# A change to a kernel

A Trainium2 kernel in raw Bass. Each change is traced through the code before it is run; then its result is given, and at the end why.

## The inputs

The reference program's inputs, by name, type and shape:

~~~text
L0_attn_hidden_states: float32 [2, 512, 512]
L0_attn_in_proj_w: float32 [18560, 512]
L0_attn_conv_w: float32 [10240, 1, 4]
L0_attn_conv_b: float32 [10240]
L0_attn_dt_bias: float32 [128]
L0_attn_A_log: float32 [128]
L0_attn_D: float32 [128]
L0_attn_norm_weight: float32 [8192]
L0_attn_out_proj_w: float32 [512, 8192]
L0_ffn_W: float32 [512, 512]
L0_ffn_b: float32 [512]
L0_ffn_A: float32 [64, 512]
L0_ffn_B: float32 [512, 64]
L0_ffn_gate_w: float32 [4, 512]
L0_ffn_gate_b: float32 [4]
~~~

## The kernel

This version passes the check below. Parts that the changes do not touch are left out, as marked.

~~~python
from contextlib import ExitStack
import numpy as np
import concourse.bass as bass
from concourse import mybir
F32 = mybir.dt.float32
F32R = mybir.dt.float32r
ALU = mybir.AluOpType
ACT = mybir.ActivationFunctionType
AXX = mybir.AxisListType.X
P = 128
NB, L, HID = 2, 512, 512
HEADS, HD, STATE, GROUPS, TAPS = 128, 64, 128, 8, 4
INTER = HEADS * HD
GN = GROUPS * STATE
KT = HID // P
NJ = L // P
STEPS = INTER // P
PER_GROUP = STEPS // GROUPS
EPS = 1e-5
RANKS = (8, 16, 32, 64)
MAXR = RANKS[-1]
NR = len(RANKS)
AG = MAXR + NR
# ... lines 24 to 43 stand in the diff
    with ExitStack() as ctx:
        def sb(name, shape, dt=F32):
            return ctx.enter_context(nc.sbuf_tensor(name, shape, dt))
        def sem(name):
            return ctx.enter_context(nc.semaphore(name))
        cs_dram = nc.dram_tensor("cs_rows", [NB, HEADS, L], F32, kind="Internal").ap()
        ident = sb("ident", [P, P])
# ... lines 51 to 55 left out
        w_b_sb = sb("w_b_sb", [MAXR, HID])
        b_row = sb("b_row", [P, HID])
        bg_row = sb("bg_row", [P, NR])
        minus_half = sb("minus_half", [P, NJ])
        xTh = sb("xTh", [P, KT, L], F32R)
        xTl = sb("xTl", [P, KT, L], F32R)
# ... lines 62 to 67 stand in the diff
        raw_o = sb("raw_o", [P, 2, HID])
        wn = sb("wn", [P, HID])
        woh = sb("woh", [P, 2, HID], F32R)
        wol = sb("wol", [P, 2, HID], F32R)
        cs_row = sb("cs_row", [P, 2, 2, L])
        mt = sb("mt", [P, 2, 2, TRIW])
        st = sb("st", [P, 2, 2, NJ, 2])
        stp = sb("stp", [P, 2, NPAR])
        hb = sb("hb", [P, 2, L + TAPS - 1])
        cv = sb("cv", [P, 2, L])
        th = sb("th", [P, 2, L])
# ... lines 79 to 85 left out
        xl = sb("xl", [P, 2, L], F32R)
        sq = sb("sq", [P, 2, L])
# ... lines 88 to 97 stand in the diff
        stats = sb("stats", [P, NJ, 6])
        mv = sb("mv", [P, NJ, 2])
        ve = sb("ve", [P, NJ])
        rstd = sb("rstd", [P, NJ])
        ag = sb("ag", [P, NJ, AG])
        sc = sb("sc", [P, NJ, NR])
        smax = sb("smax", [P, NJ])
        eq = sb("eq", [P, NJ, NR])
# ... lines 106 to 108 left out
        pr = sb("pr", [P, NJ, NR])
        psel = sb("psel", [P, NJ])
# ... lines 111 to 119 stand in the diff
            return ctx.enter_context(nc.psum_tensor(name, [P, L], F32))
        bo = [bank(f"bo{j}") for j in range(NJ)]
        bh, bg, bt, by = bank("bh"), bank("bg"), bank("bt"), bank("by")
# ... lines 123 to 125 left out
        ld_x, ld_pw = sem("ld_x"), sem("ld_pw")
        ld_raw = [sem(f"ld_raw{i}") for i in range(2)]
        ld_rawo = [sem(f"ld_rawo{i}") for i in range(2)]
        ld_cs = [sem(f"ld_cs{i}") for i in range(2)]
        st_cs, st_out = sem("st_cs"), sem("st_out")
        pv, pa, pp, pe_ = sem("pro_dve"), sem("pro_act"), sem("pro_pool"), sem("pro_pe")
        a_hev, a_th, a_tg, a_ex, a_xh, a_sq, a_wh, a_g = (sem(n) for n in (
# ... lines 133 to 140 stand in the diff
            return n * per + (CR + (per if k is None else k))
        def landed(n, u):
            return n * 8 + (16 - 8 * u)
        def apart(eng):
            eng.sem_inc(waited, 1)
        def start(eng, sems):
            for s in sems:
                eng.sem_inc(s, CR)
        def slots(eng, b, slot, group_end):
            last = b * GROUPS + (GROUPS - 1)
            for m in (-2, -1, 0, 1):
                slot(b, m, m % 2, m, (m - 2) % PER_GROUP, b * GROUPS, False)
            with eng.Fori(0, GROUPS - 1) as r:
                for u in range(2):
                    slot(b, r * PER_GROUP + (2 + u), u, 2, u, b * GROUPS + r, u == 0)
                with eng.Fori(1, PER_GROUP // 2) as q:
                    for u in range(2):
                        slot(b, r * PER_GROUP + q * 2 + (2 + u), u, 2, q * 2 + u, b * GROUPS + r, False)
                group_end(b, b * GROUPS + r, 1)
            for m in range(STEPS + 2 - PER_GROUP, STEPS + 2):
                slot(b, m, m % 2, m, (m - 2) % PER_GROUP, last, m == STEPS + 2 - PER_GROUP)
            group_end(b, last, 0)
        def no_end(b, g, more):
            pass
# ... lines 165 to 182 stand in the diff
            sp.dma_start(b_row[:, :], b_ffn.unsqueeze(0).broadcast_to([P, HID])).then_inc(ld_const, 16)
            sp.dma_start(bg_row[:, :], b_gate.unsqueeze(0).broadcast_to([P, NR])).then_inc(ld_const, 16)
            def load_pair(b, n, par_, src):
                sp.wait_ge(p_wl, did(b * LOADS + (n - 2)))
                sp.dma_start(raw[:, par_, :], src).then_inc(ld_raw[par_], 16)
            def group_slot(b, g, u, at):
                if at + 1 < GROUPS:
                    load_pair(b, g + 1, (u + 1) % 2, w_bc[bass.ds(g + 1, 1)].rearrange("a p c -> p (a c)"))
            def slot(b, m, u, at, kk, grp, first):
                if has(at, 2):
                    load_pair(b, m + (2 + GROUPS), u, w_step[bass.ds(m + 2, 1)].rearrange("a p c -> p (a c)"))
                if has(at, 0):
                    sp.wait_ge(p_wol, did(b * STEPS + (m - 2)))
                    sp.dma_start(raw_o[:, u, :],
                                 w_out[bass.ds(m, 1)].rearrange("a p c -> p (a c)")).then_inc(ld_rawo[u], 16)
                if has(at, 1):
                    sp.wait_ge(v_d, did(b * STEPS + (m - 1), 2))
                    sp.dma_start(
                        cs_row[:, (u + 1) % 2, :, :].rearrange("p h l -> p (h l)"),
# ... lines 202 to 209 stand in the diff
                sp.dma_start(raw_o[:, 0, :], w_dt).then_inc(ld_pw, 16)
                sp.dma_start(raw_o[:, 1, 0:KT * AG], w_ag).then_inc(ld_pw, 16)
                groups(sp, b, group_slot)
                sp.wait_ge(pv, b * PRO_DVE + PRO_DVE_CS)
                sp.dma_start(cs_dram[bass.ds(b, 1)].rearrange("a h l -> h (a l)"), csT).then_inc(st_cs, 16)
# ... lines 215 to 221 stand in the diff
        @block.scalar
        def _(act):
# ... lines 224 to 226 left out
            def split_hi(b, n, u):
                act.wait_ge(ld_raw[u], landed(b * LOADS + n, u))
                act.activation(wh[:, u, :], raw[:, u, :], ACT.Copy).then_inc(a_wh, 1)
            def evacuate(b, un, u, src):
                act.wait_ge(v_tap, did(b * UNITS + (un - 2), 3))
                act.activation(hb[:, u, TAPS - 1:], src[:, :], ACT.Copy).then_inc(a_hev, 1)
            def tanh_conv(b, un, u):
                act.wait_ge(v_tap, did(b * UNITS + un, 3))
# ... lines 235 to 240 stand in the diff
                    act.wait_ge(t_c, did(b * GROUPS + g))
                    evacuate(b, g * 2 + 1, 1, bg)
                if 1 <= at:
                    act.wait_ge(t_gm, did(b * GROUPS + (g - 1)))
                    for j in range(NJ - 1):
                        e = act.activation(gt[:, bass.ds(g - 1, 1), OFF[j] + P:OFF[j] + TRI[j]]
                                           .rearrange("p a c -> p (a c)"),
                                           bo[j][:, P:TRI[j]], ACT.Copy, scale=0.25)
                    e.then_inc(a_g, 1)
# ... lines 250 to 270 stand in the diff
                    act.wait_ge(t_out, did(b * STEPS + (m - 3)))
                    act.activation(xh[:, 1 - u, :], xg[:, 1 - u, :], ACT.Copy).then_inc(a_xh, 1)
                if has(at, 0):
                    act.wait_ge(t_g, did(b * STEPS + m))
                    act.wait_ge(v_sg, did(b * STEPS + (m - 1)))
                    act.activation(tg[:, :], bg[:, :], ACT.Tanh, scale=0.5).then_inc(a_tg, 1)
                if has(at, -1):
                    act.wait_ge(p_sqa, did(b * STEPS + (m - 3)))
                    act.activation(sq[:, 1 - u, :], xg[:, 1 - u, :], ACT.Square).then_inc(a_sq, 1)
                if has(at, 2):
                    if at >= 0:
                        act.wait_ge(t_g, did(b * STEPS + m))
# ... lines 283 to 290 stand in the diff
                e.then_inc(pa, 1)
# ... lines 292 to 300 stand in the diff
                act.activation(ex[:, :, :], sc[:, :, :], ACT.Exp).then_inc(pa, 1)
                groups(act, b, group_slot)
                slots(act, b, slot, no_end)
        @block.gpsimd
        def _(pool):
# ... lines 306 to 319 left out
            def split_lo(b, n, u):
                pool.wait_ge(a_wh, did(b * LOADS + n))
                pool.tensor_tensor(wl[:, u, :], raw[:, u, :], wh[:, u, :].bitcast(F32), ALU.subtract)\
                    .then_inc(p_wl, 1)
# ... lines 324 to 328 left out
            def first_tap(b, un, u):
                pool.wait_ge(a_hev, did(b * UNITS + un))
                pool.wait_ge(v_h2, did(b * UNITS + (un - 2)))
                pool.wait_ge(p_stp, did(b * UNITS + un))
                apart(pool)
# ... lines 334 to 347 stand in the diff
                    pool.wait_ge(ld_rawo[1 - u], landed(b * STEPS + (m - 1), 1 - u))
                    pool.wait_ge(p_wol, did(b * STEPS + (m - 2)))
# ... lines 350 to 364 left out
                if has(at, -1):
                    pool.wait_ge(a_xh, did(b * STEPS + (m - 1)))
                    pool.tensor_tensor(xl[:, 1 - u, :], xg[:, 1 - u, :], xh[:, 1 - u, :].bitcast(F32),
                                       ALU.subtract).then_inc(p_xl, 1)
# ... lines 369 to 413 stand in the diff
            pe.wait_ge(const_ok, CONST)
            def three(dst, lhs, rhs, stop=True):
                pairs = [(lhs[a], rhs[c]) for a, c in ((0, 0), (0, 1), (1, 0))]
                for n, (a, c) in enumerate(pairs):
                    for k in range(KT):
                        mm = pe.matmul(dst, a(k), c(k), start=(n == 0 and k == 0),
                                       stop=(stop and n == 2 and k == KT - 1))
                return mm
            def weights(w, u, kind):
                return lambda k: w[:, u, (kind * KT + k) * P:(kind * KT + k + 1) * P]
            def tokens(t, j=None):
                return lambda k: t[:, k, :] if j is None else t[:, k, P * j:P * (j + 1)]
            def project(dst, u, kind):
                return three(dst[:, :], (weights(wh, u, kind), weights(wl, u, kind)), (tokens(xTh), tokens(xTl)))
            def group_slot(b, g, u, at):
                if 0 <= at < GROUPS:
                    pe.wait_ge(p_wl, did(b * LOADS + g))
# ... lines 431 to 441 stand in the diff
                    pe.wait_ge(v_g, did(b * GROUPS + (g - 2)))
                    for j in range(NJ):
# ... lines 444 to 449 stand in the diff
                    pe.wait_ge(p_wl, did(b * LOADS + (m + GROUPS)))
                    pe.wait_ge(a_hev, did(b * UNITS + (m + (2 * GROUPS - 1))))
                    project(bh, u, 0).then_inc(t_hs, 1)
                if has(at, -1):
# ... lines 454 to 460 stand in the diff
                                           mt[:, v, h, OFF[j]:OFF[j] + TRI[j]], start=(j == 0),
                                           stop=(j == NJ - 1))
                    mm.then_inc(t_y, 1)
                if has(at, 0):
                    if at == 0:
                        pe.wait_ge(a_hev, did(b * UNITS + (2 * GROUPS - 1)))
                    pe.wait_ge(v_sg, did(b * STEPS + (m - 1)))
                    project(bg, u, 1).then_inc(t_g, 1)
                if has(at, -2):
# ... lines 470 to 479 stand in the diff
                    mm.then_inc(t_out, 1)
                if has(at, 0):
                    pe.wait_ge(v_h2, did(b * UNITS + (m + 2 * GROUPS)))
                    pe.wait_ge(v_x, did(b * STEPS + (m - 1)))
                    for j in range(NJ):
                        mm = pe.transpose(bt[:, P * j:P * (j + 1)], h2[:, u, P * j:P * (j + 1)], ident[:, :])
                    mm.then_inc(t_t, 1)
            def group_end(b, g, more):
                pe.wait_ge(p_sqa, did(g * PER_GROUP + (PER_GROUP - 1)))
                pe.wait_ge(v_y1, did(g * PER_GROUP + (PER_GROUP - 1 + more)))
                for j in range(NJ):
# ... lines 491 to 536 stand in the diff
                for k in range(TAPS - 1):
                    if k:
# ... lines 539 to 545 left out
            def group_slot(b, g, u, at):
# ... lines 547 to 549 left out
                if at >= 1:
                    dve.wait_ge(a_g, did(b * GROUPS + (g - 1)))
                    for j in range(NJ):
                        i = dve.scalar_tensor_tensor(
                            out=gt[:, bass.ds(g - 1, 1), OFF[j]:OFF[j] + P].rearrange("p a c -> p (a c)"),
                            in0=bo[j][:, 0:P], scalar=0.25, in1=causal[:, :], op0=ALU.mult, op1=ALU.mult)
                    i.then_inc(v_g, 1)
# ... lines 557 to 565 stand in the diff
                dve.wait_ge(a_ex, did(b * STEPS + m, 2, h + 1))
                dve.tensor_tensor(mt[:, u, h, :], mt[:, u, h, :],
                                  gt[:, bass.ds(kk, 1), :].rearrange("p a c -> p (a c)"),
                                  ALU.mult).then_inc(v_m, 1)
            def slot(b, m, u, at, kk, grp, first):
                v = 1 - u
# ... lines 572 to 584 stand in the diff
                    dve.scalar_tensor_tensor(out=y1[:, :], in0=h2[:, v, :], scalar=stp[:, v, 5:6], in1=by[:, :],
                                             op0=ALU.mult, op1=ALU.add).then_inc(v_y1, 1)
                    dve.wait_ge(v_y1, did(b * STEPS + (m - 1)))
                    dve.wait_ge(p_xl, did(b * STEPS + (m - 3)))
                    dve.wait_ge(a_sq, did(b * STEPS + (m - 3)))
                    dve.tensor_tensor(xg[:, v, :], y1[:, :], sg[:, v, :], ALU.mult).then_inc(v_xg, 1)
                if has(at, 0):
                    dve.wait_ge(t_t, did(b * STEPS + (m - 2)))
                    silu_conv(b, m + 2 * GROUPS, u)
                    dve.wait_ge(a_tg, did(b * STEPS + m))
# ... lines 595 to 617 stand in the diff
                    done[0] += 1
                    ins.then_inc(pv, 1)
# ... lines 620 to 628 stand in the diff
                    tick(dve.bn_aggr(mv[:, j, :], stats[:, j, :]))
# ... lines 630 to 638 stand in the diff
                for j in range(NJ):
                    link(dve.tensor_tensor(xTl[:, :, P * j:P * (j + 1)],
# ... lines 641 to 657 stand in the diff
                dve.wait_ge(p_st, did(b * STEPS - 1))
                link(dve.tensor_scalar(dv, bg[:, :], hp[:, 0:1], None, ALU.add))
# ... lines 660 to 665 stand in the diff
                link(dve.tensor_tensor(pr[:, :, :], ex[:, :, :], over_r(rse[:, :]), ALU.mult))
                link(dve.tensor_reduce(psel[:, :], pr[:, :, :], AXX, ALU.max))
# ... lines 668 to 688 left out
                link(dve.scalar_tensor_tensor(out=dw, in0=dh, scalar=2.0, in1=dm, op0=ALU.mult, op1=ALU.add))
                link(dve.tensor_scalar(dh, dw, nA[:, 1:2], None, ALU.mult))
# ... lines 691 to 713 stand in the diff
    import concourse.bacc as bacc
    from concourse.bass_utils import run_bass_kernel_spmd as run
    np_ = {k.split("_", 1)[1]: np.asarray(v) for k, v in inputs.items()}
    at = {k: np_[k] for k in np_}
# ... lines 718 to 752 left out
~~~

## The check

Each version is built for the chip and then run in the instruction-level simulator with its race detector on. The run must end, and the outputs must be finite and agree with the reference within bounds. A version can fail by a data race, a semaphore race, a deadlock, NaN or inf, wrong values, a read of memory that it has not written, or a refusal by the build. The simulator fills memory that was never written with NaN and refuses most reads of bytes that still belong to an earlier tile.

## Change 1, to the kernel above

~~~diff
--- before.py
+++ after.py
@@ -24,20 +24,26 @@
 TRI = [L - P * j for j in range(NJ)]
 OFF = [sum(TRI[:j]) for j in range(NJ)]
 TRIW = sum(TRI)
+ON_ACT = (0, 1)
+ON_DVE = ((OFF[0], OFF[0] + P), (OFF[1], OFF[1] + P), (OFF[2], TRIW))
 UNITS = 2 * GROUPS + STEPS
 LOADS = GROUPS + STEPS
 NPAR = 7
 SERIES = [1.0 / (2 * k + 1) for k in range(8)]
-PRO_ACT, PRO_POOL, PRO_PE = 6, 5, 6
+PRO_ACT = 6
+(POOL_RSTD, POOL_DT, POOL_AG, POOL_FFN, POOL_ACC), PRO_POOL = range(1, 6), 5
+(PE_XT, PE_DT, PE_AG, PE_FFN, PE_UT, PE_CS, PE_LORA), PRO_PE = range(1, 8), 7
 PRO_DVE_VAR = 2 * NJ + 1
 PRO_DVE_XN = PRO_DVE_VAR + NJ
 PRO_DVE_XT = PRO_DVE_XN + NJ
-PRO_DVE_SC = PRO_DVE_XT + 5
-PRO_DVE_ABS = PRO_DVE_SC + 2
-PRO_DVE_UM = PRO_DVE_ABS + 17
+PRO_DVE_ABS = PRO_DVE_XT + 2
+PRO_DVE_AG = PRO_DVE_ABS + 2
+PRO_DVE_SC = PRO_DVE_AG + 4
+PRO_DVE_UM = PRO_DVE_SC + 16
 PRO_DVE_CS = PRO_DVE_UM + 16
 PRO_DVE_UT = PRO_DVE_CS + 1
-PRO_DVE = PRO_DVE_UT + NJ + 2 * NJ
+PRO_DVE_TAB = PRO_DVE_UT + 2 * NJ
+PRO_DVE = PRO_DVE_TAB + NJ
 CONST = 10
 CR = 4
 def mixer_kernel(nc, x, w_step, w_bc, w_dt, w_out, par, headpar, w_ffn, w_ag, w_b, b_ffn, b_gate, out):
@@ -62,6 +68,7 @@
         gt = sb("gt", [P, GROUPS, TRIW])
         tab = sb("tab", [P, STEPS, 2, NJ, 2])
         acc = sb("acc", [P, NJ, HID])
+        x_all = sb("x_all", [P, NB, NJ, HID])
         raw = sb("raw", [P, 2, 2 * KT * P])
         wh = sb("wh", [P, 2, 2 * KT * P], F32R)
         wl = sb("wl", [P, 2, 2 * KT * P], F32R)
@@ -88,10 +95,8 @@
         sqa = sb("sqa", [P, L])
         ms = sb("ms", [P, NJ])
         rr = sb("rr", [P, NJ])
-        rr2 = sb("rr2", [P, NJ])
         gflat = gt[:, :, :].rearrange("p g c -> p (g c)")
-        xin = gflat[:, 0:NJ * HID].rearrange("p (j d) -> p j d", j=NJ)
-        xn = gflat[:, NJ * HID:2 * NJ * HID].rearrange("p (j d) -> p j d", j=NJ)
+        xn = gflat[:, 0:NJ * HID].rearrange("p (j d) -> p j d", j=NJ)
         raw_f = mt[:, :, :, :].rearrange("p a b c -> p (a b c)")[:, 0:KT * HID]
         whf = wh[:, :, :].rearrange("p a c -> p (a c)")
         wlf = wl[:, :, :].rearrange("p a c -> p (a c)")
@@ -111,9 +116,9 @@
         rpsel = sb("rpsel", [P, NJ])
         msk = sb("msk", [P, NR, NJ])
         seen = sb("seen", [P, NR, NJ])
-        um = sb("um", [P, NJ, MAXR])
-        uT = sb("uT", [MAXR, L])
-        dv, dm, dab, de = cv[:, 0], cv[:, 1], th[:, 0], th[:, 1]
+        um = gflat[:, GROUPS * TRIW - NJ * MAXR:].rearrange("p (j c) -> p j c", j=NJ)
+        uT = gflat[0:MAXR, GROUPS * TRIW - NJ * MAXR - L:GROUPS * TRIW - NJ * MAXR]
+        dv, dm, dab, de = (mt[:, 1, :, :].rearrange("p b c -> p (b c)")[:, L * n:L * (n + 1)] for n in range(4))
         dz, dw, dh, dden = sg[:, 0], sg[:, 1], y1[:, :], xg[:, 0]
         dtT, csT = xg[:, 1], sq[:, 0]
         def bank(name):
@@ -133,8 +138,8 @@
             "a_hev", "a_th", "a_tg", "a_ex", "a_xh", "a_sq", "a_wh", "a_g"))
         p_tap, p_wl, p_stp, p_st, p_wn, p_woh, p_wol, p_xl, p_sqa, p_zero, p_rr = (sem(n) for n in (
             "p_tap", "p_wl", "p_stp", "p_st", "p_wn", "p_woh", "p_wol", "p_xl", "p_sqa", "p_zero", "p_rr"))
-        v_tap, v_h2, v_y1, v_xg, v_sg, v_d, v_m, v_x, v_g, v_ms, v_rr, v_acc = (sem(n) for n in (
-            "v_tap", "v_h2", "v_y1", "v_xg", "v_sg", "v_d", "v_m", "v_x", "v_g", "v_ms", "v_rr", "v_acc"))
+        v_tap, v_h2, v_y1, v_xg, v_sg, v_d, v_m, v_x, v_g, v_ms, v_acc = (sem(n) for n in (
+            "v_tap", "v_h2", "v_y1", "v_xg", "v_sg", "v_d", "v_m", "v_x", "v_g", "v_ms", "v_acc"))
         t_b, t_c, t_gm, t_hs, t_g, t_t, t_y, t_out, t_ss = (sem(n) for n in (
             "t_b", "t_c", "t_gm", "t_hs", "t_g", "t_t", "t_y", "t_out", "t_ss"))
         def did(n, per=1, k=None):
@@ -165,18 +170,22 @@
         def has(m, k):
             return 0 <= m + k < STEPS
         def groups(eng, b, slot):
-            slot(b, -1, 1, -1)
-            slot(b, 0, 0, 0)
-            with eng.Fori(0, GROUPS // 2 - 1) as q:
+            for g in (-1, 0, 1):
+                slot(b, g, g % 2, g)
+            with eng.Fori(1, GROUPS // 2 - 1) as q:
                 for u in range(2):
-                    slot(b, q * 2 + (1 + u), (1 + u) % 2, 1)
-            slot(b, GROUPS - 1, (GROUPS - 1) % 2, GROUPS - 1)
-            slot(b, GROUPS, 0, GROUPS)
+                    slot(b, q * 2 + u, u, 2)
+            for g in (GROUPS - 2, GROUPS - 1, GROUPS):
+                slot(b, g, g % 2, g)
+        def xb(b):
+            return x_all[:, bass.ds(b, 1)].rearrange("p b j d -> p (b j) d")
         def bc(ap, j=NJ, n=HD):
             return ap.unsqueeze(3).broadcast_to([P, j, 2, n])
         block = ctx.enter_context(nc.Block())
         @block.sync
         def _(sp):
+            sp.dma_start(x_all[:, :, :, :].rearrange("p b j d -> p (b j) d"),
+                         x.rearrange("b (j p) d -> p (b j) d", p=P)).then_inc(ld_x, 16)
             sp.dma_start(par_sb[:, :, :], par).then_inc(ld_const, 16)
             sp.dma_start(hp[:, :], headpar).then_inc(ld_const, 16)
             sp.dma_start(w_b_sb[:, :], w_b).then_inc(ld_const, 16)
@@ -202,8 +211,6 @@
                         cs_dram[bass.ds(b, 1), bass.ds(m * 2 + 2, 2), :].rearrange("a h l -> a (h l)")
                         .broadcast_to([P, 2 * L])).then_inc(ld_cs[(u + 1) % 2], 16)
             with sp.Fori(0, NB) as b:
-                sp.wait_ge(v_m, did(b * STEPS - 1, 2))
-                sp.dma_start(xin, x[bass.ds(b, 1)].rearrange("a (j p) d -> p (a j) d", p=P)).then_inc(ld_x, 16)
                 sp.wait_ge(t_y, did(b * STEPS - 1))
                 sp.dma_start(raw_f, w_ffn).then_inc(ld_pw, 16)
                 sp.wait_ge(p_wol, did(b * STEPS - 1))
@@ -215,7 +222,7 @@
                 sp.wait_ge(st_cs, b * 16 + 16)
                 apart(sp)
                 slots(sp, b, slot, no_end)
-                sp.wait_ge(v_acc, did(b * GROUPS + (GROUPS - 1)))
+                sp.wait_ge(v_acc, did(b * GROUPS + (GROUPS - 1), NJ))
                 sp.dma_start(out[bass.ds(b, 1)].rearrange("a (j p) d -> p (a j) d", p=P), acc[:, :, :])\
                     .then_inc(st_out, 16)
             sp.wait_ge(st_out, NB * 16 + 16)
@@ -235,6 +242,12 @@
                 act.wait_ge(v_h2, did(b * UNITS + (un - 2)))
                 act.activation(th[:, u, :], cv[:, u, :], ACT.Tanh, scale=0.5).then_inc(a_th, 1)
             def group_slot(b, g, u, at):
+                if at + 1 < GROUPS:
+                    if at >= 1:
+                        act.wait_ge(t_c, did(b * GROUPS + (g - 1)))
+                    else:
+                        act.wait_ge(pe_, b * PRO_PE + PE_FFN)
+                    split_hi(b, g + 1, (u + 1) % 2)
                 if 0 <= at < GROUPS:
                     act.wait_ge(t_b, did(b * GROUPS + g))
                     evacuate(b, g * 2, 0, bh)
@@ -250,21 +263,18 @@
                 if 0 <= at < GROUPS:
                     tanh_conv(b, g * 2, 0)
                     tanh_conv(b, g * 2 + 1, 1)
-                if at + 1 < GROUPS:
-                    if at >= 1:
-                        act.wait_ge(t_c, did(b * GROUPS + (g - 1)))
-                    else:
-                        act.wait_ge(pe_, b * PRO_PE + PRO_PE)
-                    split_hi(b, g + 1, (u + 1) % 2)
             def decays(b, m, u, h):
                 act.wait_ge(v_d, did(b * STEPS + m, 2, h + 1))
-                act.activation(mt[:, u, h, :], mt[:, u, h, :], ACT.Exp).then_inc(a_ex, 1)
+                for lo, hi in ON_DVE:
+                    act.activation(mt[:, u, h, lo:hi], mt[:, u, h, lo:hi], ACT.Exp)
+                for j in ON_ACT:
+                    e = act.activation(mt[:, u, h, OFF[j] + P:OFF[j] + TRI[j]], cs_row[:, u, h, P * (j + 1):L],
+                                       ACT.Exp, bias=st[:, u, 0, j, h:h + 1])
+                e.then_inc(a_ex, 1)
             def slot(b, m, u, at, kk, grp, first):
                 if has(at, 0):
-                    decays(b, m, u, 0)
                     act.wait_ge(t_hs, did(b * STEPS + m))
                     evacuate(b, m + 2 * GROUPS, u, bh)
-                    decays(b, m, u, 1)
                     tanh_conv(b, m + 2 * GROUPS, u)
                 if has(at, -1):
                     act.wait_ge(v_xg, did(b * STEPS + (m - 1)))
@@ -283,8 +293,11 @@
                     else:
                         act.wait_ge(t_c, did(b * GROUPS + (GROUPS + m)))
                     split_hi(b, m + (2 + GROUPS), u)
+                if has(at, 1):
+                    decays(b, m + 1, 1 - u, 0)
+                    decays(b, m + 1, 1 - u, 1)
             with act.Fori(0, NB) as b:
-                act.wait_ge(pe_, b * PRO_PE + 1)
+                act.wait_ge(pe_, b * PRO_PE + PE_XT)
                 for j in range(NJ):
                     e = act.activation(xTh[:, :, P * j:P * (j + 1)],
                                        bo[j][:, :].rearrange("p (k t) -> p k t", k=KT), ACT.Copy)
@@ -292,9 +305,9 @@
                 act.wait_ge(ld_pw, b * 48 + 48)
                 act.wait_ge(t_g, did(b * STEPS - 1))
                 act.wait_ge(t_out, did(b * STEPS - 1))
-                act.activation(whf, raw_f, ACT.Copy).then_inc(pa, 1)
                 act.activation(woh[:, 0, :], raw_o[:, 0, :], ACT.Copy).then_inc(pa, 1)
                 act.activation(woh[:, 1, 0:KT * AG], raw_o[:, 1, 0:KT * AG], ACT.Copy).then_inc(pa, 1)
+                act.activation(whf, raw_f, ACT.Copy).then_inc(pa, 1)
                 act.wait_ge(pv, b * PRO_DVE + PRO_DVE_ABS)
                 act.activation(de, dab, ACT.Exp, scale=-1.0).then_inc(pa, 1)
                 act.wait_ge(pv, b * PRO_DVE + PRO_DVE_SC)
@@ -334,14 +347,26 @@
                 pool.tensor_scalar(cv[:, u, :], hb[:, u, TAPS - 1:], stp[:, u, TAPS - 1:TAPS],
                                    stp[:, u, TAPS:TAPS + 1], ALU.mult, ALU.add).then_inc(p_tap, 1)
             def group_slot(b, g, u, at):
+                if at + 1 < GROUPS:
+                    split_lo(b, g + 1, (u + 1) % 2)
                 if 0 <= at < GROUPS:
                     unit_params(b, g * 2, 0)
                     unit_params(b, g * 2 + 1, 1)
                     first_tap(b, g * 2, 0)
                     first_tap(b, g * 2 + 1, 1)
-                if at + 1 < GROUPS:
-                    split_lo(b, g + 1, (u + 1) % 2)
             def slot(b, m, u, at, kk, grp, first):
+                if first:
+                    rms(grp - 1)
+                if has(at, 1):
+                    if has(at, -1):
+                        pool.wait_ge(v_x, did(b * STEPS + (m - 1)))
+                    else:
+                        pool.wait_ge(v_x, did(b * STEPS - 1))
+                        pool.wait_ge(pv, b * PRO_DVE + PRO_DVE_TAB)
+                    apart(pool)
+                    pool.tensor_copy(st[:, 1 - u].rearrange("p a j h -> p (a j h)"),
+                                     tab[:, bass.ds(m + 1, 1)].rearrange("p s a j h -> p (s a j h)"))\
+                        .then_inc(p_st, 1)
                 if has(at, 0):
                     first_tap(b, m + 2 * GROUPS, u)
                 if has(at, -1):
@@ -369,45 +394,37 @@
                 if has(at, 1):
                     if has(at, -1):
                         pool.wait_ge(v_y1, did(b * STEPS + (m - 1)))
-                        pool.wait_ge(v_x, did(b * STEPS + (m - 1)))
-                    else:
-                        pool.wait_ge(v_x, did(b * STEPS - 1))
-                        pool.wait_ge(pv, b * PRO_DVE + PRO_DVE)
                     unit_params(b, m + (2 * GROUPS + 1), 1 - u)
-                    apart(pool)
-                    pool.tensor_copy(st[:, 1 - u].rearrange("p a j h -> p (a j h)"),
-                                     tab[:, bass.ds(m + 1, 1)].rearrange("p s a j h -> p (s a j h)"))\
-                        .then_inc(p_st, 1)
                 if has(at, 2):
                     split_lo(b, m + (2 + GROUPS), u)
-            def group_end(b, g, more):
-                pool.wait_ge(t_ss, did(g))
+            def rms(g):
+                pool.wait_ge(v_ms, did(g))
+                pool.tensor_tensor(rr[:, :], ms[:, :], minus_half[:, :], ALU.pow).then_inc(p_rr, 1)
                 apart(pool)
                 pool.memset(sqa[:, :], 0.0).then_inc(p_zero, 1)
                 pool.wait_ge(p_zero, did(g) + 1)
-                pool.wait_ge(v_ms, did(g))
-                pool.tensor_tensor(rr[:, :], ms[:, :], minus_half[:, :], ALU.pow).then_inc(p_rr, 1)
             pool.wait_ge(p_zero, CR + 1)
             pool.wait_ge(ld_const, 80)
             pool.tensor_scalar(par_sb[:, :, 5:6], par_sb[:, :, 5:6], 0.5, 1.0, ALU.mult, ALU.mult)\
                 .then_inc(const_ok, 1)
             pool.wait_ge(const_ok, CONST)
             with pool.Fori(0, NB) as b:
-                pool.wait_ge(ld_x, b * 16 + 16)
-                pool.wait_ge(st_out, b * 16 + 16)
-                for j in range(NJ):
-                    e = pool.tensor_tensor(acc[:, j, :], xin[:, j, :], b_row[:, :], ALU.add)
-                e.then_inc(pp, 1)
                 pool.wait_ge(pv, b * PRO_DVE + PRO_DVE_VAR)
                 pool.tensor_tensor(rstd[:, :], ve[:, :], minus_half[:, :], ALU.pow).then_inc(pp, 1)
                 pool.wait_ge(pa, b * PRO_ACT + 4)
-                pool.tensor_tensor(wlf, raw_f, whf.bitcast(F32), ALU.subtract).then_inc(pp, 1)
                 pool.tensor_tensor(wol[:, 0, :], raw_o[:, 0, :], woh[:, 0, :].bitcast(F32), ALU.subtract)\
                     .then_inc(pp, 1)
                 pool.tensor_tensor(wol[:, 1, 0:KT * AG], raw_o[:, 1, 0:KT * AG],
                                    woh[:, 1, 0:KT * AG].bitcast(F32), ALU.subtract).then_inc(pp, 1)
+                pool.tensor_tensor(wlf, raw_f, whf.bitcast(F32), ALU.subtract).then_inc(pp, 1)
+                pool.wait_ge(ld_x, 16)
+                pool.wait_ge(st_out, b * 16 + 16)
+                for j in range(NJ):
+                    e = pool.tensor_tensor(acc[:, j, :], xb(b)[:, j, :], b_row[:, :], ALU.add)
+                e.then_inc(pp, 1)
                 groups(pool, b, group_slot)
-                slots(pool, b, slot, group_end)
+                slots(pool, b, slot, no_end)
+                rms(b * GROUPS + (GROUPS - 1))
         @block.tensor
         def _(pe):
             start(pe, (t_b, t_c, t_gm, t_hs, t_g, t_t, t_y, t_out, t_ss))
@@ -431,11 +448,16 @@
                     if at >= 1:
                         pe.wait_ge(a_hev, did(b * UNITS + (g * 2 - 2)))
                     else:
-                        pe.wait_ge(pv, b * PRO_DVE + PRO_DVE)
+                        pe.wait_ge(pv, b * PRO_DVE + PRO_DVE_AG)
                     project(bh, u, 0).then_inc(t_b, 1)
                     if at >= 1:
                         pe.wait_ge(a_hev, did(b * UNITS + (g * 2 - 1)))
                     project(bg, u, 1).then_inc(t_c, 1)
+                if at == 0:
+                    lora_turned(b)
+                if at == 1:
+                    scan_rows_turned(b)
+                    pe.wait_ge(pv, b * PRO_DVE + PRO_DVE)
                 if at >= 1:
                     pe.wait_ge(v_h2, did(b * UNITS + (g * 2 - 1)))
                     pe.wait_ge(a_g, did(b * GROUPS + (g - 2)))
@@ -444,6 +466,23 @@
                         mm = pe.matmul(bo[j][:, 0:TRI[j]], h2[:, 0, P * j:P * (j + 1)], h2[:, 1, P * j:L],
                                        start=True, stop=True)
                     mm.then_inc(t_gm, 1)
+            def lora_turned(b):
+                pe.wait_ge(pv, b * PRO_DVE + PRO_DVE_UM)
+                pe.wait_ge(v_x, did(b * STEPS - 1))
+                apart(pe)
+                for j in range(NJ):
+                    mm = pe.transpose(bt[0:MAXR, P * j:P * (j + 1)], um[:, j, :], ident[:, :])
+                mm.then_inc(pe_, 1)
+            def scan_rows_turned(b):
+                pe.wait_ge(pv, b * PRO_DVE + PRO_DVE_UT)
+                pe.wait_ge(v_ms, did(b * GROUPS - 1))
+                for dst, src in ((bt, csT), (by, dtT)):
+                    for j in range(NJ):
+                        mm = pe.transpose(dst[:, P * j:P * (j + 1)], src[:, P * j:P * (j + 1)], ident[:, :])
+                mm.then_inc(pe_, 1)
+                for j in range(NJ):
+                    mm = pe.matmul(bo[j][:, :], uT[:, P * j:P * (j + 1)], w_b_sb[:, :], start=False, stop=True)
+                mm.then_inc(pe_, 1)
             def slot(b, m, u, at, kk, grp, first):
                 v = 1 - u
                 if has(at, 0):
@@ -454,7 +493,8 @@
                     pe.wait_ge(v_m, did(b * STEPS + (m - 1), 2))
                     pe.wait_ge(v_x, did(b * STEPS + (m - 1)))
                     pe.wait_ge(v_y1, did(b * STEPS + (m - 2)))
-                    pe.wait_ge(v_ms, did(grp - 1))
+                    if first:
+                        pe.wait_ge(v_ms, did(grp - 1))
                     for j in range(NJ):
                         for h in range(2):
                             mm = pe.matmul(by[HD * h:HD * (h + 1), P * j:L], xt[:, v, j, HD * h:HD * (h + 1)],
@@ -470,10 +510,11 @@
                     pe.wait_ge(p_xl, did(b * STEPS + (m - 2)))
                     pe.wait_ge(p_wol, did(b * STEPS + (m - 2)))
                     if first:
-                        pe.wait_ge(v_acc, did(grp - 1))
                         pe.wait_ge(a_g, did(b * GROUPS + (GROUPS - 1)))
                         pe.wait_ge(v_g, did(b * GROUPS + (GROUPS - 1)))
                     for j in range(NJ):
+                        if first:
+                            pe.wait_ge(v_acc, did(grp - 1, NJ, j + 1))
                         for n, (a, c) in enumerate(((xh, woh), (xh, wol), (xl, woh))):
                             mm = pe.matmul(bo[j][:, :], a[:, u, P * j:P * (j + 1)], c[:, u, :],
                                            start=(first and n == 0), stop=False, skip_group_check=True)
@@ -491,46 +532,33 @@
                     mm = pe.matmul(by[:, j:j + 1], sqa[:, P * j:P * (j + 1)], ones[:, 0:1], start=True, stop=True)
                 mm.then_inc(t_ss, 1)
             with pe.Fori(0, NB) as b:
-                pe.wait_ge(v_acc, did(b * GROUPS - 1))
+                pe.wait_ge(v_acc, did(b * GROUPS - 1, NJ))
                 pe.wait_ge(pv, b * PRO_DVE + PRO_DVE_XN)
                 for j in range(NJ):
                     for k in range(KT):
                         mm = pe.transpose(bo[j][:, P * k:P * (k + 1)], xn[:, j, P * k:P * (k + 1)], ident[:, :])
                 mm.then_inc(pe_, 1)
                 pe.wait_ge(pv, b * PRO_DVE + PRO_DVE_XT)
-                pe.wait_ge(pp, b * PRO_POOL + PRO_POOL)
+                pe.wait_ge(pp, b * PRO_POOL + POOL_DT)
+                pe.wait_ge(v_sg, did(b * STEPS - 1))
+                three(bg[:, :], tuple((lambda k, w=w: w[:, 0, P * k:P * (k + 1)]) for w in (woh, wol)),
+                      (tokens(xTh), tokens(xTl))).then_inc(pe_, 1)
+                pe.wait_ge(pp, b * PRO_POOL + POOL_AG)
                 pe.wait_ge(a_hev, did(b * UNITS - 1))
                 for j in range(NJ):
                     mm = three(bh[:, AG * j:AG * (j + 1)], (tokens(xTh, j), tokens(xTl, j)),
                                tuple((lambda k, w=w: w[:, 1, AG * k:AG * (k + 1)]) for w in (woh, wol)))
                 mm.then_inc(pe_, 1)
-                pe.wait_ge(v_sg, did(b * STEPS - 1))
-                three(bg[:, :], tuple((lambda k, w=w: w[:, 0, P * k:P * (k + 1)]) for w in (woh, wol)),
-                      (tokens(xTh), tokens(xTl))).then_inc(pe_, 1)
-                for j in range(NJ):
-                    three(bo[j][:, :], (tokens(xTh, j), tokens(xTl, j)),
-                          tuple((lambda k, w=w: w[:, HID * k:HID * (k + 1)]) for w in (whf, wlf)), stop=False)
-                pe.wait_ge(pv, b * PRO_DVE + PRO_DVE_UM)
-                pe.wait_ge(v_x, did(b * STEPS - 1))
-                apart(pe)
-                for j in range(NJ):
-                    mm = pe.transpose(bt[0:MAXR, P * j:P * (j + 1)], um[:, j, :], ident[:, :])
-                mm.then_inc(pe_, 1)
-                pe.wait_ge(pv, b * PRO_DVE + PRO_DVE_UT)
-                for j in range(NJ):
-                    mm = pe.matmul(bo[j][:, :], uT[:, P * j:P * (j + 1)], w_b_sb[:, :], start=False, stop=True)
-                mm.then_inc(pe_, 1)
-                pe.wait_ge(pv, b * PRO_DVE + PRO_DVE_CS)
-                pe.wait_ge(v_ms, did(b * GROUPS - 1))
-                for dst, src in ((bt, csT), (by, dtT)):
-                    for j in range(NJ):
-                        mm = pe.transpose(dst[:, P * j:P * (j + 1)], src[:, P * j:P * (j + 1)], ident[:, :])
+                pe.wait_ge(pp, b * PRO_POOL + POOL_FFN)
+                for j in range(NJ):
+                    mm = three(bo[j][:, :], (tokens(xTh, j), tokens(xTl, j)),
+                               tuple((lambda k, w=w: w[:, HID * k:HID * (k + 1)]) for w in (whf, wlf)), stop=False)
                 mm.then_inc(pe_, 1)
                 groups(pe, b, group_slot)
                 slots(pe, b, slot, group_end)
         @block.vector
         def _(dve):
-            start(dve, (v_tap, v_h2, v_y1, v_xg, v_sg, v_d, v_m, v_x, v_g, v_ms, v_rr, v_acc))
+            start(dve, (v_tap, v_h2, v_y1, v_xg, v_sg, v_d, v_m, v_x, v_g, v_ms, v_acc))
             dve.wait_ge(const_ok, CONST)
             def taps(b, un, u):
                 dve.wait_ge(p_tap, did(b * UNITS + un))
@@ -557,9 +585,12 @@
                 if 0 <= at < GROUPS:
                     silu_conv(b, g * 2, 0)
                     silu_conv(b, g * 2 + 1, 1)
+                if at == 0:
+                    prologue_end(b)
             def exponents(b, m, u, h):
                 for j in range(NJ):
-                    i = dve.tensor_scalar(mt[:, u, h, OFF[j]:OFF[j] + TRI[j]], cs_row[:, u, h, P * j:L],
+                    n = P if j in ON_ACT else TRI[j]
+                    i = dve.tensor_scalar(mt[:, u, h, OFF[j]:OFF[j] + n], cs_row[:, u, h, P * j:P * j + n],
                                           st[:, u, 0, j, h:h + 1], 0.0, ALU.add, ALU.min)
                 i.then_inc(v_d, 1)
             def masked(b, m, u, h, kk):
@@ -572,13 +603,13 @@
                 if at == 0:
                     dve.wait_ge(a_g, did(b * GROUPS + (GROUPS - 1)))
                     dve.wait_ge(v_g, did(b * GROUPS + (GROUPS - 1)))
-                if has(at, 0):
-                    dve.wait_ge(ld_cs[u], landed(b * STEPS + m, u))
-                    dve.wait_ge(p_st, did(b * STEPS + m))
-                    dve.wait_ge(t_y, did(b * STEPS + (m - 2)))
-                    exponents(b, m, u, 0)
-                    exponents(b, m, u, 1)
+                if first:
+                    mean_square(grp - 1)
+                if has(at, 0):
                     masked(b, m, u, 0, kk)
+                if first:
+                    add_group(grp - 1)
+                if has(at, 0):
                     taps(b, m + 2 * GROUPS, u)
                 if has(at, -1):
                     dve.wait_ge(t_y, did(b * STEPS + (m - 1)))
@@ -595,23 +626,28 @@
                     dve.scalar_tensor_tensor(out=sg[:, u, :], in0=tg[:, :], scalar=1.0, in1=bg[:, :],
                                              op0=ALU.add, op1=ALU.mult).then_inc(v_sg, 1)
                     masked(b, m, u, 1, kk)
+                if has(at, 1):
+                    dve.wait_ge(ld_cs[v], landed(b * STEPS + (m + 1), v))
+                    dve.wait_ge(p_st, did(b * STEPS + (m + 1)))
+                    dve.wait_ge(t_y, did(b * STEPS + (m - 1)))
+                    exponents(b, m + 1, v, 0)
+                    exponents(b, m + 1, v, 1)
+                if has(at, 0):
                     dve.wait_ge(t_t, did(b * STEPS + m))
                     dve.wait_ge(t_y, did(b * STEPS + (m - 2)))
                     dve.tensor_tensor(xt[:, u, :, :].rearrange("p j (h c) -> p j h c", h=2),
                                       bt[:, :].rearrange("p (j h c) -> p j h c", j=NJ, h=2),
                                       bc(st[:, u, 1, :, :]), ALU.mult).then_inc(v_x, 1)
-            def group_end(b, g, more):
+            def mean_square(g):
                 dve.wait_ge(t_ss, did(g))
-                dve.tensor_scalar(ms[:, :], by[:, 0:NJ], 0.25 / (INTER // GROUPS), EPS, ALU.mult, ALU.add)\
+                dve.tensor_scalar(ms[:, :], by[:, 0:NJ], 1.0 / (INTER // GROUPS), 4 * EPS, ALU.mult, ALU.add)\
                     .then_inc(v_ms, 1)
+            def add_group(g):
                 dve.wait_ge(p_rr, did(g))
-                dve.tensor_scalar(rr2[:, :], rr[:, :], 0.5, None, ALU.mult).then_inc(v_rr, 1)
-                dve.wait_ge(v_rr, did(g))
                 dve.wait_ge(t_out, did(g * PER_GROUP + (PER_GROUP - 1)))
                 for j in range(NJ):
-                    i = dve.scalar_tensor_tensor(out=acc[:, j, :], in0=bo[j][:, :], scalar=rr2[:, j:j + 1],
-                                                 in1=acc[:, j, :], op0=ALU.mult, op1=ALU.add)
-                i.then_inc(v_acc, 1)
+                    dve.scalar_tensor_tensor(out=acc[:, j, :], in0=bo[j][:, :], scalar=rr[:, j:j + 1],
+                                             in1=acc[:, j, :], op0=ALU.mult, op1=ALU.add).then_inc(v_acc, 1)
             def prologue(b):
                 done = [0]
                 def tick(ins):
@@ -620,9 +656,10 @@
                 def link(ins):
                     tick(ins)
                     dve.wait_ge(pv, b * PRO_DVE + done[0])
-                dve.wait_ge(ld_x, b * 16 + 16)
-                for j in range(NJ):
-                    tick(dve.bn_stats(stats[:, j, :], xin[:, j, :]))
+                dve.wait_ge(ld_x, 16)
+                dve.wait_ge(v_m, did(b * STEPS - 1, 2))
+                for j in range(NJ):
+                    tick(dve.bn_stats(stats[:, j, :], xb(b)[:, j, :]))
                 dve.wait_ge(pv, b * PRO_DVE + done[0])
                 apart(dve)
                 for j in range(NJ):
@@ -630,9 +667,9 @@
                 dve.wait_ge(pv, b * PRO_DVE + done[0])
                 link(dve.tensor_scalar(ve[:, :], mv[:, :, 1], EPS, None, ALU.add))
                 assert done[0] == PRO_DVE_VAR
-                dve.wait_ge(pp, b * PRO_POOL + 2)
-                for j in range(NJ):
-                    link(dve.tensor_scalar(xn[:, j, :], xin[:, j, :], mv[:, j, 0:1], rstd[:, j:j + 1],
+                dve.wait_ge(pp, b * PRO_POOL + POOL_RSTD)
+                for j in range(NJ):
+                    link(dve.tensor_scalar(xn[:, j, :], xb(b)[:, j, :], mv[:, j, 0:1], rstd[:, j:j + 1],
                                            ALU.subtract, ALU.mult))
                 assert done[0] == PRO_DVE_XN
                 dve.wait_ge(pa, b * PRO_ACT + 1)
@@ -641,17 +678,8 @@
                                            bo[j][:, :].rearrange("p (k t) -> p k t", k=KT),
                                            xTh[:, :, P * j:P * (j + 1)].bitcast(F32), ALU.subtract))
                 assert done[0] == PRO_DVE_XT
-                dve.wait_ge(pe_, b * PRO_PE + 2)
-                link(dve.tensor_copy(ag[:, :, :].rearrange("p j c -> p (j c)"), bh[:, 0:NJ * AG]))
-                link(dve.tensor_tensor(sc[:, :, :], ag[:, :, MAXR:AG],
-                                       bg_row[:, :].unsqueeze(1).broadcast_to([P, NJ, NR]), ALU.add))
-                link(dve.tensor_reduce(smax[:, :], sc[:, :, :], AXX, ALU.max))
-                over_r = lambda t: t.unsqueeze(2).broadcast_to([P, NJ, NR])
-                link(dve.tensor_tensor(eq[:, :, :], sc[:, :, :], over_r(smax[:, :]), ALU.is_equal))
-                link(dve.tensor_tensor(sc[:, :, :], sc[:, :, :], over_r(smax[:, :]), ALU.subtract))
-                assert done[0] == PRO_DVE_SC
-                dve.wait_ge(pe_, b * PRO_PE + 3)
-                dve.wait_ge(a_th, did(b * UNITS - 1))
+                dve.wait_ge(pe_, b * PRO_PE + PE_DT)
+                dve.wait_ge(t_y, did(b * STEPS - 1))
                 dve.wait_ge(a_sq, did(b * STEPS - 1))
                 dve.wait_ge(p_xl, did(b * STEPS - 1))
                 dve.wait_ge(p_sqa, did(b * STEPS - 1))
@@ -660,6 +688,16 @@
                 link(dve.scalar_tensor_tensor(out=dab, in0=dv, scalar=-1.0, in1=dv, op0=ALU.mult, op1=ALU.max))
                 assert done[0] == PRO_DVE_ABS
                 link(dve.tensor_scalar(dm, dv, 0.0, None, ALU.max))
+                dve.wait_ge(pe_, b * PRO_PE + PE_AG)
+                link(dve.tensor_copy(ag[:, :, :].rearrange("p j c -> p (j c)"), bh[:, 0:NJ * AG]))
+                assert done[0] == PRO_DVE_AG
+                link(dve.tensor_tensor(sc[:, :, :], ag[:, :, MAXR:AG],
+                                       bg_row[:, :].unsqueeze(1).broadcast_to([P, NJ, NR]), ALU.add))
+                link(dve.tensor_reduce(smax[:, :], sc[:, :, :], AXX, ALU.max))
+                over_r = lambda t: t.unsqueeze(2).broadcast_to([P, NJ, NR])
+                link(dve.tensor_tensor(eq[:, :, :], sc[:, :, :], over_r(smax[:, :]), ALU.is_equal))
+                link(dve.tensor_tensor(sc[:, :, :], sc[:, :, :], over_r(smax[:, :]), ALU.subtract))
+                assert done[0] == PRO_DVE_SC
                 dve.wait_ge(pa, b * PRO_ACT + PRO_ACT)
                 link(dve.tensor_reduce(se[:, :], ex[:, :, :], AXX, ALU.add))
                 link(dve.reciprocal(rse[:, :], se[:, :]))
@@ -691,23 +729,26 @@
                 link(dve.tensor_tensor_scan(csT, ones[:, :], dh, 0.0, ALU.mult, ALU.add))
                 link(dve.tensor_scalar(dtT, dw, 0.5, None, ALU.mult))
                 assert done[0] == PRO_DVE_CS
-                dve.wait_ge(pe_, b * PRO_PE + 4)
-                link(dve.tensor_copy(uT[:, :], bt[0:MAXR, :]))
+                dve.wait_ge(pe_, b * PRO_PE + PE_UT)
+                link(dve.tensor_copy(uT, bt[0:MAXR, :]))
                 assert done[0] == PRO_DVE_UT
-                dve.wait_ge(pe_, b * PRO_PE + 5)
-                for j in range(NJ):
-                    link(dve.tensor_tensor(acc[:, j, :], bo[j][:, :], acc[:, j, :], ALU.add))
-                dve.wait_ge(pe_, b * PRO_PE + 6)
+            def prologue_end(b):
+                dve.wait_ge(pe_, b * PRO_PE + PE_CS)
                 for kind, src, sign in ((0, bt, -1.0), (1, by, 1.0)):
                     for j in range(NJ):
-                        link(dve.tensor_scalar(tab[:, :, kind, j, :],
-                                               src[:, P * j:P * (j + 1)].rearrange("p (i h) -> p i h", h=2),
-                                               sign, None, ALU.mult))
-                assert done[0] == PRO_DVE
+                        dve.tensor_scalar(tab[:, :, kind, j, :],
+                                          src[:, P * j:P * (j + 1)].rearrange("p (i h) -> p i h", h=2),
+                                          sign, None, ALU.mult).then_inc(pv, 1)
+                dve.wait_ge(pe_, b * PRO_PE + PE_LORA)
+                dve.wait_ge(pp, b * PRO_POOL + POOL_ACC)
+                for j in range(NJ):
+                    dve.tensor_tensor(acc[:, j, :], bo[j][:, :], acc[:, j, :], ALU.add).then_inc(pv, 1)
             with dve.Fori(0, NB) as b:
                 prologue(b)
                 groups(dve, b, group_slot)
-                slots(dve, b, slot, group_end)
+                slots(dve, b, slot, no_end)
+                mean_square(b * GROUPS + (GROUPS - 1))
+                add_group(b * GROUPS + (GROUPS - 1))
 _HEADS = [h for i in range(STEPS) for h in (16 * (i // 8) + i % 8, 16 * (i // 8) + i % 8 + 8)]
 _INS = ["x", "w_step", "w_bc", "w_dt", "w_out", "par", "headpar", "w_ffn", "w_ag", "w_b", "b_ffn", "b_gate"]
 def kernel(**inputs):
~~~

### Trace

1. Hunks in order.
- Constants: `ON_ACT`, `ON_DVE`, named `POOL_*` and `PE_*` counts, new `PRO_DVE_*` order.
- Buffers: `x_all` is added; `rr2`, `um`, `uT` and `xin` lose their own bytes; `xn`, `um`, `uT` alias `gt`; `dv, dm, dab, de` alias `mt[:,1]`.
- Semaphores: `v_rr` goes; `v_acc` counts NJ per group.
- `groups`: slots -1, 0, 1 are peeled, a loop from 1 to 2 follows, then 6, 7, 8.
- SP: one x load; the per-batch load and its `v_m` wait go.
- ACT: `split_hi` moves first in `group_slot`; `decays` becomes ten activations a step, four of which also read `cs_row` and `st`, and runs one slot early.
- Pool: `rms`, `st` copy moved first, prologue reordered.
- PE: `lora_turned` and `scan_rows_turned` move into groups; the prologue is reordered.
- DVE: `exponents` shortened and one slot early; `mean_square` and `add_group` move into slots; `prologue_end`.

2. Prologue counts. `PRO_DVE_XT` + 2 (`dv`, `dab`) = ABS; + 2 (`dm`, `ag` copy) = AG; + 4 = SC. The old block of 17 after ABS included `dm`, so 16 remain to UM. After UT come 8 table ops (TAB) and 4 `acc` ops. ACT order is xTh 1, woh0 2, woh1 3, whf 4; Pool waits for 4. Pool's five increments match the names. The counts agree.

3. Can the new order deadlock? PE group slot 0 needs `PRO_DVE_AG` and `p_wl`; the split behind `p_wl` needs `PE_FFN` (4), issued before groups. DVE's prologue ends on `PE_UT`, which PE gives after `t_c(0)` and UM; UM precedes that DVE wait. PE slot 1 waits for `PRO_DVE`, which DVE issues at the end of its slot 0 after two convolutions that need only `t_b(0)`, `t_c(0)`, ACT and Pool. No cycle there.

4. Aliases in `gt`: 8*1280 = 10240 columns. `um` is 9984..10239 and `uT` 9472..9983, both inside group 7 (from 8960). Group 7 is written in slot 8, behind PE's later Gram matmuls, while `uT` is last read by PE in slot 1. `xn` is 0..2047, groups 0 and 1, read by the transposes before `PE_XT`. Batch 1 rewrites are behind `dve.wait_ge(v_m, did(b * STEPS - 1, 2))`, moved into DVE. These hold.

5. Aliases in `mt`: `raw_f` is 2048 of `mt[:,0]`'s 2560 columns, the four d-buffers 2048 of `mt[:,1]`. Step 0's exponents write `mt[:,0]` in slot -1; DVE has passed `PE_CS`, which PE gives after waiting for `POOL_FFN`, hence after the last `raw_f` read. Fine.

6. Arithmetic. 0.5*(0.25s/N + e)^-0.5 equals (s/N + 4e)^-0.5, so dropping `rr2` keeps the value. The ranges of `ON_DVE` and the tails for j = 0, 1 cover 1280 columns once. The dropped `min` concerns off-diagonal blocks, where the scan difference should already be non-positive.

7. Space. `x_all` adds 2*4*512*4 = 16384 bytes; about 3 KiB are freed. Some declarations are left out, so a full total cannot be formed; the sizes implied by use come to about 206 KiB against about 208 KiB usable, by the Trainium skill's SBUF page. No refusal is shown.

8. `st` is now read by ACT as bias. Pool overwrites the slot of m-1 with m+1 after `v_x(m-1)`. DVE issues that `v_x` at the end of slot m-1, after `masked(..., 1, ...)` waited for `a_ex(m-1)`. ACT's read is therefore finished. Closed by that `a_ex` wait.

9. `cs_row` is now read by ACT too: `cs_row[:, u, h, P * (j + 1):L]`. Who protects it from the next load? SP in slot m writes `cs_row[:, (u + 1) % 2]` with step m+1, replacing step m-1, after `sp.wait_ge(v_d, did(b * STEPS + (m - 1), 2))`. `v_d` says DVE has finished `exponents(m-1)`. ACT's `decays(m-1)` starts only after that same count (`act.wait_ge(v_d, ...)`). So the direct wait does not cover ACT.

10. Is there an indirect order? A middle trip, m = 10: SP first waits `p_wol(8)`. Pool handles step 8's output weights in slot 9, after `first_tap` waited for `a_hev` of step 9's unit. ACT issues that evacuation in slot 9, after `decays(9)` at the end of slot 8. ACT is strict FIFO by the Trainium skill, so `decays(9)` comes first and the DMA of step 11 follows it. The chain holds there.

11. First trips. m = -1 loads step 0 and m = 0 loads step 1; their former readers belong to the previous batch, long finished. m = 1 loads step 2 into `cs_row[:,0]`, which ACT reads in `decays(0)`, in ACT slot -1. SP slot 1's waits:
- `p_wl(9)`, from Pool slot -1, needing `a_wh(9)`. ACT slot -1 issues `split_hi(b, 9, 1)` under `has(at, 2)` before `decays` under `has(at, 1)`, so this says nothing of the decays.
- `p_wol, did(b * STEPS - 1)`: for m = 1 this is step -1, already reached by the start value or the previous batch.
- `v_d, did(b * STEPS + 0, 2)`: DVE's exponents only.
SP's slots -2, -1 and 0 wait for `p_wl(6..8)`, older `p_wol` and older `v_d`. None depends on `a_ex(0)` or a later ACT instruction.

12. Correction check to step 10: m = 2 waits `p_wol(0)`, from Pool slot 1, after the evacuation of slot 1, which follows `decays(1)`. So m = 2 is covered and m = 1 alone is open, once in each batch. When `v_d` reaches step 0's second half, SP may issue the DMA while ACT still has up to ten activations, four of which read `cs_row[:,0]`. The reads and the DMA write share bytes with nothing between them.

13. Remaining. `rr` and `ms`: DVE waits `p_rr(g)` before the next `mean_square`. `sqa` memset follows `v_ms`, which follows `t_ss`. PE's per-j `v_acc` wait covers each `bo[j]`. These hold.

14. Weighing: the one fault found is the DMA of step 2 into `cs_row[:,0]` against ACT's `decays(0)`, unordered on every schedule. A race detector should report it in batch 0 before any value comparison. The forecast is a data race.

Verdict before the run: it fails with a data race (chance of passing: 6 in 100).

### Result

The version failed with a data race.

~~~text
RaceCondition: Single-core race (core 0)
WRITE(cs_row) without proper synchronization with prior op READ(cs_row) which is Activation instruction #81, but this WRITE is only synchronized with Activation instructions through #76. The current op is SDMA packets on HWDGE queue of SP (qSPDynamicHW) engines 0,1,2,3,4,5,6,7,8,9,10,11,12,13,14,15 (#26 on engine 0).
Prior Instruction I-968 : ACT Activation out=[dt.float32@mt_set+640:[[5120, 128], [1, 256]]] in=[dt.float32@cs_row_set+256:[[2048, 128], [1, 256]], dt.float32@st_set+2:[[32, 128], [1, 1]], 1, 0] func=ActivationFunctionType.Exp  update:S[a_ex]++1
Current Instruction I-192 :  SP DMACopy out=[dt.float32@cs_row_set:[[2048, 128], [1, 1024]], R64[SP_bcreg0_lo:SP_bcreg0_hi]] in=[dt.float32@cs_rows_set:R[SP_tmp_190][[0, 128], [1, 1024]], R64[SP_bcreg0_lo:SP_bcreg0_hi]] queue=qSPDynamicHW mode=Copy oob_is_err=True cce_op=AluOpType.bypass single_packet=False ant_dge_precooked=True  update:S[ld_cs0]+=16
~~~

## Trying a fix

Steps 9 to 12 of the trace already found this fault. The WRITE is SP's DMACopy I-192 into `cs_row_set`; the unfinished READ is Activation #81, I-968, a tail activation at offset 256, and the WRITE is synchronized only through #76. A repair can make SP wait for `a_ex`.

~~~diff
--- before.py
+++ after.py
@@ -206,5 +206,5 @@
                                  w_out[bass.ds(m, 1)].rearrange("a p c -> p (a c)")).then_inc(ld_rawo[u], 16)
                 if has(at, 1):
-                    sp.wait_ge(v_d, did(b * STEPS + (m - 1), 2))
+                    sp.wait_ge(a_ex, did(b * STEPS + (m - 1), 2))
                     sp.dma_start(
                         cs_row[:, (u + 1) % 2, :, :].rearrange("p h l -> p (h l)"),
~~~

`a_ex` rises twice a step, after the last tail read of each half, and ACT has waited for `v_d` by then, so one wait covers ACT's and DVE's reads. The count has the form that `masked` uses, and the first trips ask for at most the start value 4. `decays(m-1)` ends ACT slot m-2 and needs only SP loads from slot m-2 or earlier, so no cycle shows. The main risk is a second fault that the race hid. Chance of passing: 83 in 100.

The patched version failed with a data race.

~~~text
RaceCondition: Single-core race (core 0)
READ(ms) without proper synchronization with prior op WRITE(ms) which is DVE instruction #209, but this READ is only synchronized with DVE instructions through #196.
Prior Instruction I-5118 : DVE TensorScalarPtr wait:S[t_ss]>=R[DVE_tmp_5115] out=[dt.float32@ms_set:[[4, 128], [1, 4]]] in=[dt.float32@by_set:[[512, 128], [1, 4]], 0.0009765625, 0.00004] op0=AluOpType.mult reverse0=False op1=AluOpType.add reverse1=False apply_transpose=False is_tensor_scalar_addr=False is_scalar_tensor_tensor=False is_tensor_tensor_scan=False negate_second_output=False  update:S[v_ms]++1
Current Instruction I-2180 :  PL TensorTensor wait:S[v_ms]>=R[Pool_tmp_2177] out=[dt.float32@rr_set:[[4, 128], [1, 4]]] in=[dt.float32@ms_set:[[4, 128], [1, 4]], dt.float32@minus_half_set:[[4, 128], [1, 4]]] op=AluOpType.pow  update:S[p_rr]++1
~~~

### A second try, on top of the first

The run shows the first fault gone and another that it hid. Pool's I-2180 reads `ms` while DVE's write #209 is ordered only through #196. In `slots`, `first` is also true at r = 0, where step 0 opens the batch and no finished group precedes it. There `mean_square(-1)` finds `t_ss` at its start value 4, writes `ms` and lifts `v_ms` to 5. Pool's `rms(-1)` asks only for 4, so nothing orders its read. The extra pass also shifts `v_ms`, `p_rr`, `p_zero` and `v_acc`, and batch 1 would repeat group 7. The change's `if first:` lines for `rms`, `mean_square` and `add_group` set this off. A repair must skip all three at r = 0, while PE keeps `first` there for `start`. Peeling r = 0 with its own `at` keeps the deferral.

~~~diff
--- before.py
+++ after.py
@@ -156,11 +156,14 @@
             for m in (-2, -1, 0, 1):
                 slot(b, m, m % 2, m, (m - 2) % PER_GROUP, b * GROUPS, False)
-            with eng.Fori(0, GROUPS - 1) as r:
+            def middle(r, at):
                 for u in range(2):
-                    slot(b, r * PER_GROUP + (2 + u), u, 2, u, b * GROUPS + r, u == 0)
+                    slot(b, r * PER_GROUP + (2 + u), u, at, u, b * GROUPS + r, u == 0)
                 with eng.Fori(1, PER_GROUP // 2) as q:
                     for u in range(2):
-                        slot(b, r * PER_GROUP + q * 2 + (2 + u), u, 2, q * 2 + u, b * GROUPS + r, False)
+                        slot(b, q * 2 + (r * PER_GROUP + (2 + u)), u, at, q * 2 + u, b * GROUPS + r, False)
                 group_end(b, b * GROUPS + r, 1)
+            middle(0, 2)
+            with eng.Fori(1, GROUPS - 1) as r:
+                middle(r, 3)
             for m in range(STEPS + 2 - PER_GROUP, STEPS + 2):
                 slot(b, m, m % 2, m, (m - 2) % PER_GROUP, last, m == STEPS + 2 - PER_GROUP)
@@ -356,5 +359,5 @@
                     first_tap(b, g * 2 + 1, 1)
             def slot(b, m, u, at, kk, grp, first):
-                if first:
+                if first and at > 2:
                     rms(grp - 1)
                 if has(at, 1):
@@ -604,9 +607,9 @@
                     dve.wait_ge(a_g, did(b * GROUPS + (GROUPS - 1)))
                     dve.wait_ge(v_g, did(b * GROUPS + (GROUPS - 1)))
-                if first:
+                if first and at > 2:
                     mean_square(grp - 1)
                 if has(at, 0):
                     masked(b, m, u, 0, kk)
-                if first:
+                if first and at > 2:
                     add_group(grp - 1)
                 if has(at, 0):
~~~

Groups 0 to 6 are now handled at the seven later `first` slots and group 7 after `slots`, eight passes a batch, so `did(g)` names the right increment for `v_ms`, `p_rr`, `p_zero` and `v_acc`. `has` answers alike for 2 and 3 with every printed offset. The peel adds instructions and rests on left-out lines using `at` in the same way. A third hidden fault, in the moved prologue or the aliases, is the larger risk. Chance of passing: 72 in 100.

The patched version passed the check.

The run confirms both repairs together, in the simulator only, as the patched version was not run on a chip. The `a_ex` wait and the skipped group -1 calls cure their faults and quiet nothing. No part of the change is given up: the deferral stays, at the price of every engine's group 0 trips being written out once more. The second try's forecast leaned on `at` in left-out lines; the passing run bears that out without testing the peel alone.

## Why change 1 failed

The rule for the first fault is the Trainium skill's: engines run in parallel and only semaphores order them, so a reload must be ordered, by a direct wait or by a chain of waits, after the reads of each engine that reads the buffer. Before the change only `exponents` read `cs_row` and ACT worked in place on `mt`, so `v_d` sufficed. A chip could overwrite unread rows too.

The rule for the second fault is that `did(g)` names an increment by its place in the count, so above its start value a semaphore must rise exactly `per` times for each unit that is counted, and for nothing else that its waits do not add in, as `did(g) + 1` does for `p_zero`. Before the change `group_end` ran once for each finished group, eight times a batch, and never for group -1. In batch 0 the waits on semaphores in a call for group -1 ask only for the start value 4, or on `p_zero` for the 5 that Pool has already waited for, so none of them holds it back; in batch 1 the same call asks for group 7, whose counts have already been reached. Its increments then let later waits pass one group early, and its `add_group` adds to `acc` a product that belongs to no group. On a chip that is wrong data whatever the timing of the reported read.

The trace in hindsight. Steps 9, 11 and 12 found the first fault: `v_d` covers DVE only, and SP's slot 1 reaches ACT no further than `split_hi` of load 9.

Step 13's "These hold" is false, as the first try's run shows. `slots` passes `first` as true at r = 0 too, so each batch makes nine calls of `rms`, `mean_square` and `add_group` where `did` counts eight. After the call for group -1, `v_acc` is already 4 + 4 = 8, the value that `did(0, NJ)` stands for, so the `v_acc` wait that the step names passes too early. With that, step 14's "the one fault found" missed a second one.

Two details are loose: in step 1 `xin` had no bytes of its own, being a view of `gt`, and in step 9 the h = 0 call of `decays` starts one `v_d` count earlier than SP's wait. Step 7's "about 206 KiB" rested on left-out declarations; the runs reached the simulator, so the build accepted the space. Step 10's chain through `p_wol` leans partly on Pool lines left out, and step 12's claim that "m = 1 alone is open" leans on it; the patch guards every trip, so its pass does not test that claim.

To carry over. When a change gives a buffer a second reading engine, check that each reload is ordered after that engine's reads as well, by a wait on its count or by a chain of waits, and run the first trips by hand, because an indirect chain may not yet have started there. When work moves from the end of one group to the start of the next, count its calls: the first start has no group behind it, and one extra increment shifts every later wait.
